# A change to a kernel

A Trainium2 kernel in raw Bass. Each change is traced through the code before it is run; then its result is given, and at the end why.

## The inputs

From the reference program:

~~~python
kernel_name = 'mk_xattn_ffn_d1_seqx_r2_1e09b0'
~~~

The reference program's inputs, by name, type and shape:

~~~text
x: float32 [32, 512, 512]
ctx_1024: float32 [32, 512, 512]
L0_xattn_igate_w: float32 [8, 1536]
L0_xattn_igate_b: float32 [8]
L0_xattn_fgate_w: float32 [8, 1536]
L0_xattn_fgate_b: float32 [8]
L0_xattn_out_w: float32 [512]
L0_ffn_attn_mask: bool [2048, 2048]
L0_ffn_Wg: float32 [512, 16]
L0_ffn_Wq: float32 [16, 512, 64]
L0_ffn_bq: float32 [16, 64]
L0_ffn_Wkv: float32 [16, 512, 128]
L0_ffn_bkv: float32 [16, 128]
L0_ffn_Wo: float32 [16, 64, 512]
L0_ffn_bo: float32 [512]
L0_ffn_ln_g: float32 [512]
L0_ffn_ln_b: float32 [512]
~~~

## The kernel

This version passes the check below. Parts that the changes do not touch are left out, as marked.

~~~python
from contextlib import ExitStack
import concourse.bass as bass
from concourse import mybir
ALU = mybir.AluOpType
ACT = mybir.ActivationFunctionType
AX = mybir.AxisListType
F32 = mybir.dt.float32
BF16 = mybir.dt.bfloat16
P = 128
MASKED = -1.0e30
LOWEST = -3.0e38
LN_EPS = 1e-5
DEN_EPS = 1e-6
class Batch:
    def __init__(self, pair, rest):
        self.pair, self.rest, self.parity = pair, rest, rest % 2
        self.number = pair * 2 + rest
        self.half = pair + rest // 2
    def __add__(self, n):
        return Batch(self.pair, self.rest + n)
class Signal:
    def __init__(self, sem, per, unit=1):
        self.sem, self.per, self.unit = sem, per, unit
    def at(self, batch, k):
        return batch.number * (self.per * self.unit) + k * self.unit
def wait(eng, signal, batch, k):
    value = signal.at(batch, k)
    if not (isinstance(value, int) and value <= 0):
        eng.wait_ge(signal.sem, value)
def hold(eng, carrier):
    eng.sem_inc(carrier, 1)
def walk(eng, nb, iteration, ahead=1):
    def one(pair, rest, full=False):
# ... lines 34 to 48 left out
def lagged(prev, cur, v):
    return (cur, v) if v >= 0 else (prev, v + 4)
def recurrence_stage(nc, scope, nb, args, x1_dram, keep):
    x, ctx, consts, gate_w, gate_b, out_w, wg = args
    S, E = x.shape[1:]
    NC = S // P
    KC = E // P
    NH = 8
    DH = E // NH
    V = DH + 1
    NE = wg.shape[2]
    NG = 2 * NH
    GC = NG + NH
    probs_all, stat_all = keep
    def sb(name, shape, dt=F32):
        return scope.enter_context(nc.sbuf_tensor("rec_" + name, shape, dt))
    def psum(name, shape, dt=F32):
        return scope.enter_context(nc.psum_tensor("rec_" + name, shape, dt))
    def signal(name, per, unit=1):
        return Signal(scope.enter_context(nc.semaphore("rec_" + name)), per, unit)
    xr = sb("x_ring", [P, 4 * NC, E])
    cin = [sb(f"ctx{p}", [P, NC, E]) for p in range(2)]
    xh = sb("x_hat", [P, NC, E])
    qt = [sb(f"q_t{p}", [P, KC, S]) for p in range(2)]
    kt = [sb(f"k_t{p}", [P, KC, S]) for p in range(2)]
    v1 = [sb(f"v_one{p}", [P, NC, NH, V]) for p in range(2)]
    kw = sb("k_weighted", [P, NC - 1, NH, DH])
# ... lines 76 to 80 left out
    hn = [sb(f"hn{i}", [P, NH, DH]) for i in range(2)]
    state = sb("state", [P, 4, V])
    decay = sb("decay", [P, NC, 4])
    decayed = sb("decayed", [P, 4, V])
    yn = sb("y", [P, NC, E])
    yt = sb("y_t", [P, KC, NC, P])
    ident = sb("ident", [P, P])
    triu = sb("triu", [P, P])
    ones = sb("ones", [P, P])
    lastrow = sb("lastrow", [P, P])
    cb = sb("consts_bf", [P, 5 + 16, P], BF16)
    gw_in = sb("gate_w_in", [P, 3, KC, NG])
    gq = sb("gate_q", [P, KC, GC])
    gk = sb("gate_k", [P, KC, GC])
    gb = sb("gate_bias", [P, GC])
    w8 = sb("out_w8", [P, E])
    wr = sb("router_w", [P, KC, NE])
    mhalf = sb("minus_half", [P, NH])
    gates = sb("gates", [P, NC, GC])
    absf = sb("abs_f", [P, NC, NH])
    lnf = sb("ln_f", [P, NC, NH])
    logf = sb("log_f", [P, NC, NH])
    cums = sb("cums", [P, NC, NH])
    gm = sb("gm", [P, 2, NC, NH])
    rest1 = sb("rest1", [P, 2, NC, NH])
    grow = sb("g_rows", [NH, S])
    mrow = sb("m_rows", [NH, S])
    mcol = sb("m_cols", [P, NC, NH])
    mend = sb("m_end", [P, NC, NH])
    exarg = sb("ex_arg", [P, 4, NC, NH])
    ex = [sb(f"ex{p}", [P, 4, NC, NH]) for p in range(2)]
    rin = sb("rows_in", [P, NC, 2, 4, NH], BF16)
    rows = [sb(f"rows{p}", [P, S], BF16) for p in range(2)]
    xstat = sb("x_stat", [P, NC, 6])
    xagg = sb("x_agg", [P, NC, 2])
    xve = sb("x_ve", [P, NC])
    xrn = sb("x_rn", [P, NC, 2])
    ystat = sb("y_stat", [P, NC, 6])
    yagg = sb("y_agg", [P, NC, 2])
    yve = sb("y_ve", [P, NC])
    yrn = [sb(f"y_rn{p}", [P, NC, 2]) for p in range(2)]
    den = [sb(f"den{i}", [P, NH]) for i in range(2)]
    ssum = [sb(f"ssum{i}", [P, NH]) for i in range(2)]
    harg = [sb(f"harg{i}", [P, NH]) for i in range(2)]
    hrs = [sb(f"hrs{i}", [P, NH]) for i in range(2)]
    logit = sb("logit", [P, NC, NE])
# ... lines 127 to 133 left out
    o2_ps = psum("o2_ps", [P, 4 * P])
    u_ps = psum("u_ps", [P, 4 * P])
    tp_ps = psum("tp_ps", [P, 4 * P])
    sm_ps = psum("sm_ps", [P, 4 * P])
    x_in = [[signal(f"x_in{p}{c}", 1, 16) for c in range(NC)] for p in range(2)]
    c_in = [[signal(f"c_in{p}{c}", 1, 16) for c in range(NC)] for p in range(2)]
    x1_st = [[signal(f"x1_st{p}{c}", 1, 16) for c in range(NC)] for p in range(2)]
    const_in = signal("const_in", 1)
# ... lines 142 to 148 stand in the diff
    x_hat = signal("x_hat_done", NC)
    a_tp = signal("a_tp", 2 * NC)
    a_ev = signal("a_ev", 2 * NC)
    sm_full = signal("sm_full", 6)
    sm_read = signal("sm_read", 6)
    a_link = signal("a_link", 4)
    absd = signal("absd", 1)
    splus_t = signal("splus_t", 1)
    splus = signal("splus", 1)
    logfd = signal("logfd", 1)
    g_done = signal("g_done", 1)
    m_done = signal("m_done", 1)
    rin_done = signal("rin_done", 1)
    exarg_done = signal("exarg_done", 1)
    ex_done = signal("ex_done", 1)
    v1_done = signal("v1_done", NC)
    kw_done = signal("kw_done", NC - 1)
# ... lines 166 to 169 left out
    o1_full = signal("o1_full", 8)
    o2_full = signal("o2_full", 6)
    u_full = signal("u_full", 6)
    t_done = signal("t_done", 6)
    num_done = signal("num_done", 8)
    st_done = signal("st_done", 6)
    std_done = signal("std_done", 2)
    dec_done = signal("dec_done", 1)
    den_link = signal("den_link", 5 * NC)
    sq_done = signal("sq_done", NC)
    harg_done = signal("harg_done", NC)
    hrs_done = signal("hrs_done", NC)
    hn_done = signal("hn_done", NC)
    hw_done = signal("hw_done", NC)
    x1_done = signal("x1_done", NC)
    y_var = signal("y_var", NC)
    y_tmp = signal("y_tmp", 2 * NC)
    y_rs = signal("y_rs", NC)
# ... lines 188 to 204 stand in the diff
    def dram_tile(t, batch, c):
        n = batch.number
        rowsl = slice(c * P, (c + 1) * P)
        return t[n, rowsl, :] if isinstance(n, int) else t[bass.ds(n, 1), rowsl, :].rearrange("a p e -> (a p) e")
    block = scope.enter_context(nc.Block())
    @block.sync
    def _(sp):
        for dst, src in ((ident, consts[0]), (triu, consts[1]), (ones, consts[2]), (lastrow, consts[3])):
            sp.dma_start(dst[:], src).then_inc(const_in.sem, 16)
# ... lines 214 to 216 left out
        sp.dma_start(wr[:], wg).then_inc(const_in.sem, 16)
# ... lines 218 to 221 left out
        def load_x(batch, c):
            old = batch + -4
# ... lines 224 to 227 left out
            if not isinstance(batch.number, int) or before.number >= 0:
                wait(sp, x_var, before, c + 1)
                hold(sp, carrier["sp"])
            if not isinstance(batch.number, int) or old.number >= 0:
                sp.wait_ge(x1_st[p][c].sem, (old.half + 1) * 16)
            hold(sp, carrier["sp"])
            sp.dma_start(ring(batch, c), dram_tile(x, batch, c)).then_inc(x_in[p][c].sem, 16)
        def load_ctx(batch, c):
            p = batch.parity
            old = batch + -2
            if c < NC - 1:
                wait(sp, kw_done, old, c + 1)
                hold(sp, carrier["sp"])
# ... lines 241 to 247 stand in the diff
            wait(sp, x1_done, batch, c + 1)
            hold(sp, carrier["sp"])
            sp.dma_start(dram_tile(x1_dram, batch, c), ring(batch, c)).then_inc(x1_st[batch.parity][c].sem, 16)
        def iteration(prev, cur, nxt, after):
            if after is not None:
                for c in range(NC):
                    load_x(after, c)
# ... lines 255 to 261 left out
        walk(sp, nb, iteration, ahead=2)
        for p in range(2):
            for c in range(NC):
                sp.wait_ge(x1_st[p][c].sem, 16 * (nb // 2))
    @block.gpsimd
    def _(pool):
        for p in range(2):
            nc.gpsimd.memset(v1[p][:], 1.0)
            nc.gpsimd.memset(rows[p][:], 0.0)
        nc.gpsimd.memset(rin[:], 0.0)
        nc.gpsimd.memset(exarg[:], 0.0)
# ... lines 273 to 333 stand in the diff
        pe.wait_ge(const_in.sem, 16 * NLOADS)
        pe.wait_ge(setup.sem, NSETUP)
        pe.wait_ge(ones_set.sem, 1)
        ident_bf, mask_bf = cb[:, 0, :], cb[:, 1:5, :]
        sel_g = cb[:, 5:13, :]
        sel_m = cb[:, 13:21, :]
        def begin_small(batch, k):
            b = batch
            if k > 1:
                wait(pe, sm_read, b, k - 1)
            else:
                wait(pe, sm_read, b + -1, 6)
            hold(pe, carrier["pe"])
        def transposes(src, c):
# ... lines 348 to 421 stand in the diff
                    else:
                        wait(pe, r_ev, prev + -1, NC)
                else:
# ... lines 425 to 434 stand in the diff
            o = l_ps[u % 2]
            if u == 0:
                wait(pe, sm_read, cur, 6)
            wait(pe, d_done, cur, u - 1)
            nc.tensor.matmul(o[:], ident_bf, mask_bf.rearrange("p k s -> p (k s)"), start=True, stop=False)
            cols = rows[p][:, c * P:(c + 1) * P]
            nc.tensor.matmul(o[:], cols, sel_g[:, 4 * e:4 * e + 4, :].rearrange("p k s -> p (k s)"),
                             start=False, stop=False)
            for k in range(4):
                mm = nc.tensor.matmul(o[:, k * P:(k + 1) * P], sel_m[:, 4 * e + k, :], cols, start=False, stop=(k == 3))
            mm.then_inc(l_full.sem, 1)
        def scores(cur, u):
            c, e = divmod(u, 2)
            p, r, t = cur.parity, slice(DH * e, DH * (e + 1)), slice(c * P, (c + 1) * P)
            wait(pe, c_done, cur, u)
            for k in range(4):
                mm = nc.tensor.matmul(s_ps[:, k * P:(k + 1) * P], kt[p][r, k, t], qt[p][r, k, t], start=True, stop=True)
            mm.then_inc(s_full.sem, 1)
        def products(b, u):
            c, e = divmod(u, 2)
            p, r, t = b.parity, slice(DH * e, DH * (e + 1)), slice(c * P, (c + 1) * P)
            wait(pe, c_done, b, u + 1)
            wait(pe, num_done, b, u)
            if e == 0:
                wait(pe, v1_done, b, c + 1)
            for k in range(4):
                mm = nc.tensor.matmul(o1_ps[:, k * V:(k + 1) * V], cmat[u % 2][:, k * P:(k + 1) * P],
                                      v1[p][:, c, 2 * k + e, :], start=True, stop=True)
            mm.then_inc(o1_full.sem, 1)
            if c > 0:
                wait(pe, st_done, b, u - 1)
                wait(pe, t_done, b, u - 2)
                for k in range(4):
                    mm = nc.tensor.matmul(o2_ps[:, k * V:(k + 1) * V], qt[p][r, k, t], state[r, k, :],
                                          start=True, stop=True)
                mm.then_inc(o2_full.sem, 1)
            if c < NC - 1:
                if e == 0:
                    wait(pe, kw_done, b, c + 1)
                wait(pe, st_done, b, u)
                for k in range(4):
                    mm = nc.tensor.matmul(u_ps[r, k * V:(k + 1) * V], kw[:, c, 2 * k + e, :], v1[p][:, c, 2 * k + e, :],
                                          start=True, stop=True)
# ... lines 478 to 493 stand in the diff
        act.wait_ge(setup.sem, NSETUP)
        def normalise(batch, c, rs, rn, src, dst, done):
            wait(act, rs, batch, c + 1)
            hold(act, carrier["act"])
# ... lines 498 to 521 stand in the diff
                nc.scalar.activation(lnf[:], lnf[:], ACT.Ln, bias=1.0).then_inc(splus.sem, 1)
            if nxt is not None and s == 15:
                wait(act, exarg_done, nxt, 1)
# ... lines 525 to 542 stand in the diff
                        wait(act, r_tp, b + -1, c + 1)
                        normalise(b, c, y_rs, yrn[b.parity], ring(b, c), yn, y_done)
                slot(2 * u + 1, prev, cur, nxt)
                if u % 2 == 0:
                    b, c = lagged(prev, cur, (u - 2) // 2)
                    if b is not None:
                        wait(act, num_done, b, 2 * c + 2)
                        wait(act, harg_done, b, c)
                        nc.scalar.activation(sq[:], num[c % 2][:, :, 0:DH], ACT.Square).then_inc(sq_done.sem, 1)
                if u == 7 and prev is not None:
                    wait(act, lsub_done, prev, 1)
                    nc.scalar.activation(lexp[:], logit[:], ACT.Exp).then_inc(lexp_done.sem, 1)
        walk(act, nb, iteration)
    @block.vector
    def _(dve):
        vec = nc.vector
# ... lines 559 to 573 left out
        def moments(batch, c, src, stat, agg, tmp, var):
            hold(dve, carrier["dve"])
            vec.bn_stats(stat[:, c, :], src).then_inc(tmp.sem, 1)
            wait(dve, tmp, batch, c + 1)
            hold(dve, carrier["dve"])
            vec.bn_aggr(agg[:, c, :], stat[:, c, :]).then_inc(var.sem, 1)
        def read_small(batch, k):
            wait(dve, sm_full, batch, k)
        def link(ins, sig, batch, k):
            ins.then_inc(sig.sem, 1)
# ... lines 584 to 591 stand in the diff
                    vec.tensor_tensor(gates[:], sm_ps[:, 0:NC * GC].rearrange("p (c g) -> p c g", c=NC),
                                      gb[:].unsqueeze(1).broadcast_to([P, NC, GC]), ALU.add).then_inc(sm_read.sem, 1)
                    wait(dve, sm_read, nxt, 1)
                    f = gates[:, :, NH:NG]
                    vec.scalar_tensor_tensor(absf[:], f, -1.0, f, ALU.mult, ALU.max).then_inc(absd.sem, 1)
                elif k == 2:
                    vec.tensor_copy(cums[:].rearrange(flat), sm_ps[:, 0:NC * NH]).then_inc(sm_read.sem, 1)
                    wait(dve, sm_read, nxt, 2)
                    vec.tensor_tensor(gm[:, 0], gates[:, :, 0:NH], cums[:], ALU.subtract).then_inc(g_done.sem, 1)
                elif k == 3:
                    vec.tensor_copy(grow[:], sm_ps[0:NH, :]).then_inc(sm_read.sem, 1)
                    wait(dve, sm_read, nxt, 3)
                    vec.tensor_tensor_scan(mrow[:], grow[:], grow[:], LOWEST, ALU.max, ALU.max
                                           ).then_inc(m_done.sem, 1)
                elif k == 4:
# ... lines 607 to 610 left out
                    link(vec.tensor_tensor(rest1[:], gm[:], rin[:, :, :, 0, :].rearrange("p c a h -> p a c h"),
                                           ALU.subtract), a_link, nxt, 3)
                    link(vec.tensor_copy(rin[:, :, :, 1, :], rest1[:].rearrange("p a c h -> p c a h")), a_link, nxt, 4)
                    vec.tensor_tensor(rin[:, :, :, 2, :], rest1[:].rearrange("p a c h -> p c a h"),
                                      rin[:, :, :, 1, :], ALU.subtract).then_inc(rin_done.sem, 1)
                elif k == 5:
                    vec.tensor_copy(mend[:].rearrange(flat), sm_ps[:, 0:NC * NH]).then_inc(sm_read.sem, 1)
                    wait(dve, sm_read, nxt, 5)
                    wait(dve, ex_done, nxt + -1, 1)
                    vec.tensor_tensor(exarg[:, 0, 1:NC], mend[:, 0:NC - 1], mcol[:, 1:NC], ALU.subtract)
                    vec.tensor_tensor(exarg[:, 1], gm[:, 0], mend[:], ALU.subtract)
                    vec.scalar_tensor_tensor(exarg[:, 2].rearrange(flat), cums[:].rearrange(flat), -1.0,
                                             mcol[:].rearrange(flat), ALU.mult, ALU.subtract)
# ... lines 624 to 642 stand in the diff
            n = prev.number
            wait(dve, y_rs, prev, NC)
            vec.tensor_copy(stat_all[:, :, :, n] if isinstance(n, int) else
                            stat_all[:, :, :, bass.ds(n, 1)].rearrange("p j c b -> p j (c b)"),
                            yrn[prev.parity][:].rearrange("p c j -> p j c"))
            wait(dve, lexp_done, prev, 1)
            link(vec.tensor_reduce(lsum[:], lexp[:], AX.X, ALU.add), rt_link, prev, 2)
            link(vec.reciprocal(lrec[:], lsum[:]), rt_link, prev, 3)
            vec.tensor_tensor(probs_all[:, :, :, n] if isinstance(n, int) else
                              probs_all[:, :, :, bass.ds(n, 1)].rearrange("p c h b -> p c (h b)"),
                              lexp[:], lrec[:].unsqueeze(2).broadcast_to([P, NC, NE]), ALU.mult)
        def log_forget(nxt):
            wait(dve, splus, nxt, 1)
            vec.scalar_tensor_tensor(logf[:], gates[:, :, NH:NG], 0.0, lnf[:], ALU.min, ALU.subtract
                                     ).then_inc(logfd.sem, 1)
        def weigh(cur, u):
            wait(dve, s_full, cur, u + 1)
            wait(dve, d_done, cur, u + 1)
            wait(dve, o1_full, cur, u - 1)
            vec.tensor_tensor(cmat[u % 2][:], s_ps[:], dmat[u % 2][:], ALU.mult).then_inc(c_done.sem, 1)
        def gather_products(b, u):
            c, e = divmod(u, 2)
            r = slice(DH * e, DH * (e + 1))
            n = num[c % 2][:].rearrange("p (k e) d -> p e k d", e=2)[:, e]
            o1 = o1_ps[:, 0:4 * V].rearrange("p (k d) -> p k d", k=4)
            if c > 0:
                wait(dve, o2_full, b, u - 1)
                em = ex[b.parity][:, 0, c, e::2].unsqueeze(2).broadcast_to([P, 4, V])
                vec.tensor_tensor(inter[:], o2_ps[:, 0:4 * V].rearrange("p (k d) -> p k d", k=4), em, ALU.mult
                                  ).then_inc(t_done.sem, 1)
                wait(dve, o1_full, b, u + 1)
                wait(dve, t_done, b, u - 1)
                vec.tensor_tensor(n, o1, inter[:], ALU.add).then_inc(num_done.sem, 1)
            else:
                wait(dve, o1_full, b, u + 1)
                vec.tensor_copy(n, o1).then_inc(num_done.sem, 1)
            if c < NC - 1:
                up = u_ps[r, 0:4 * V].rearrange("p (k d) -> p k d", k=4)
                wait(dve, u_full, b, u + 1)
                if c == 0:
                    wait(dve, o2_full, b + -1, 6)
                    vec.tensor_copy(state[r], up).then_inc(st_done.sem, 1)
                else:
                    wait(dve, std_done, b, c)
                    vec.tensor_tensor(state[r], decayed[r], up, ALU.add).then_inc(st_done.sem, 1)
        def denominators(b, c):
# ... lines 689 to 695 left out
            link(vec.tensor_tensor(den[i][:], den[i][:], den[i][:], ALU.mult), den_link, b, 5 * c + 4)
        def variances(b, c):
            i = c % 2
            wait(dve, sq_done, b, c + 1)
            link(vec.tensor_reduce(ssum[i][:], sq[:], AX.X, ALU.add), den_link, b, 5 * c + 5)
            vec.scalar_tensor_tensor(harg[i][:], den[i][:], DH * LN_EPS, ssum[i][:], ALU.mult, ALU.add
                                     ).then_inc(harg_done.sem, 1)
        def head_norm(b, c):
            i = c % 2
            wait(dve, hrs_done, b, c + 1)
            wait(dve, x1_done, b, c - 1)
            vec.tensor_tensor(hn[i][:], num[i][:, :, 0:DH], hrs[i][:].unsqueeze(2).broadcast_to([P, NH, DH]),
# ... lines 708 to 713 stand in the diff
                        r = slice(DH * e, DH * (e + 1))
                        ins = vec.tensor_copy(decay[r], ex[cur.parity][r, 3, :, e::2])
                    ins.then_inc(dec_done.sem, 1)
                if u % 2 == 1:
# ... lines 718 to 750 stand in the diff
        self.number = number
class Credit(Signal):
    def __init__(self, sem, per, credit, unit=1):
        super().__init__(sem, per, unit)
        self.credit = credit
    def at(self, step, k):
# ... lines 757 to 759 left out
        self.NB, self.S, self.E, self.NE, self.DH = NB, S, E, NE, DH
# ... lines 761 to 763 left out
        self.NC = S // P
        self.T = P // self.G
        self.KC = E // P
        assert self.PK == NB and self.TOP == 2 and self.T % 8 == 0
def routing_tables(nc, scope, z, keep, tables, consts):
    probs_all, stat_all = keep
    idxp, statp, tokid, ident = tables
    C2 = z.NC * z.NE
    def sb(name, shape, dt=F32):
        return scope.enter_context(nc.sbuf_tensor("top_" + name, shape, dt))
    def sem(name):
        return scope.enter_context(nc.semaphore("top_" + name))
# ... lines 776 to 783 left out
    st_ps = scope.enter_context(nc.psum_tensor("st_ps", [P, 4 * P], F32))
# ... lines 785 to 793 left out
        vec = nc.vector
# ... lines 795 to 819 left out
    def _(pe):
        pe.wait_ge(const_in, 48)
        pe.wait_ge(idx_done, 1)
        for c in range(z.NC):
            for g in range(z.G):
                o, rows, rhs = slice(c * z.T, (c + 1) * z.T), slice(g * z.NB, (g + 1) * z.NB), slice(g * z.T, (g + 1) * z.T)
                nc.tensor.matmul(ip_ps[rows, o], idx[:, c * z.NE:(c + 1) * z.NE, :].rearrange("p h i -> p (h i)"),
                                 ident[:, rhs], start=True, stop=True)
                for j in range(2):
                    oj = slice(j * z.NC * z.T + c * z.T, j * z.NC * z.T + (c + 1) * z.T)
                    mm = nc.tensor.matmul(st_ps[rows, oj], stat_all[:, j, c, :], ident[:, rhs], start=True, stop=True)
        mm.then_inc(tab_full, 1)
def attention_logits(nc, scope, z, x1_dram, wqkv, bqkv, tables, vall, att):
    idxp, statp, tokid, ident = tables
    W3 = 3 * z.DH
    DH = z.DH
    def sb(name, shape, dt=F32):
        return scope.enter_context(nc.sbuf_tensor("log_" + name, shape, dt))
    def psum(name):
        return scope.enter_context(nc.psum_tensor("log_" + name, [P, 4 * P], F32))
    def sem(name):
        return scope.enter_context(nc.semaphore("log_" + name))
# ... lines 842 to 853 left out
    NQ = z.T // 4
    w_in = sem("w_in")
    x_in = [Signal(sem(f"x1q_in{i}"), 1, 64) for i in range(2)]
# ... lines 857 to 875 left out
        dst = gt[:].rearrange("p k h (g t) -> p k g h t", g=z.G)[:, :, :, :, bass.ds(t, 1)].rearrange(
            "p k g h t -> p k g (h t)")
# ... lines 878 to 913 left out
        vec = nc.vector
# ... lines 915 to 994 left out
    ident = tables[3]
# ... lines 996 to 999 left out
    ones = scope.enter_context(nc.sbuf_tensor("ones2", [P, P], F32))
# ... lines 1001 to 1011 left out
        vec = nc.vector
# ... lines 1013 to 1017 left out
        flat = att[:].rearrange("p c k -> p (c k)")
# ... lines 1019 to 1042 left out
def output_stage(nc, scope, z, x1_dram, ao_dram, out, wo_in, vecs, tables, vall, att):
    idxp, statp, tokid, ident = tables
    DH, E = z.DH, z.E
    HP = z.NE // 2
    def sb(name, shape, dt=F32):
        return scope.enter_context(nc.sbuf_tensor("out_" + name, shape, dt))
    def psum(name):
        return scope.enter_context(nc.psum_tensor("out_" + name, [P, 4 * P], F32))
    def sem(name):
        return scope.enter_context(nc.semaphore("out_" + name))
# ... lines 1053 to 1056 left out
    mhalf = sb("mhalf2", [P, 1])
# ... lines 1058 to 1070 left out
    agg = [sb(f"zagg{i}", [P, 2]) for i in range(2)]
    ve = [sb(f"zve{i}", [P, 1]) for i in range(2)]
# ... lines 1073 to 1077 left out
    carrier = {e: sem("carrier_" + e) for e in ("pool", "dve")}
# ... lines 1079 to 1088 left out
    x_in = [Signal(sem(f"x2_in{i}"), NQ // 2, 16 * z.G) for i in range(2)]
# ... lines 1090 to 1130 left out
        for dst, src in ((wo, wo_in), (bo, vecs[0]), (lg, vecs[1]), (lb, vecs[2])):
# ... lines 1132 to 1239 left out
        vec = nc.vector
# ... lines 1241 to 1286 left out
    NB, S, E = x.shape
    NE = wg.shape[2]
# ... lines 1289 to 1295 left out
        ident = sb(kept, "ident2", [P, P])
# ... lines 1297 to 1345 left out
    rows = lambda v: np.ascontiguousarray(np.broadcast_to(v, (P,) + v.shape))
    wg, wq, wkv, wo = a["L0_ffn_Wg"], a["L0_ffn_Wq"], a["L0_ffn_Wkv"], a["L0_ffn_Wo"]
    E, NE = wg.shape
    DH = wq.shape[2]
# ... lines 1350 to 1370 left out
~~~

## The check

Each version is built for the chip and then run in the instruction-level simulator with its race detector on. The run must end, and the outputs must be finite and agree with the reference within bounds. A version can fail by a data race, a semaphore race, a deadlock, NaN or inf, wrong values, a read of memory that it has not written, or a refusal by the build. The simulator fills memory that was never written with NaN and refuses most reads of bytes that still belong to an earlier tile. The race detector takes semaphore waits and drains, with what follows from them, as order. Queue order serves between TensorE's matmuls and transposes, except in the row-tile case below; on another engine it does not order a compute instruction's write after an earlier compute instruction's read, whatever the distance. It also counts as data races, when nothing orders them, two engines on one PSUM bank and 32-partition quadrant, reads included; two matmuls from different row tiles of one tiling mode into one bank and quadrant; and two Pool instructions in which different Q7 cores both read or both write the same 16 partitions, the cores being counted from each operand's start partition. A wait on an engine's compute instruction covers its earlier compute instructions. Most reads of SBUF or PSUM bytes last written under another tensor's name are refused, padding included.

## Change 1, to the kernel above

~~~diff
--- before.py
+++ after.py
@@ -142,7 +142,7 @@
     setup = signal("setup", 1)
     ones_set = signal("ones_set", 1)
     x_var = signal("x_var", NC)
-    x_tmp = signal("x_tmp", 2 * NC)
+    x_tmp = signal("x_tmp", 4)
     x_link = signal("x_link", NC)
     y_link = signal("y_link", NC)
     x_rs = signal("x_rs", NC)
@@ -188,17 +188,17 @@
     y_done = signal("y_done", NC)
     r_tp = signal("r_tp", NC)
     r_ev = signal("r_ev", NC)
+    rt_full = signal("rt_full", NC)
+    rt_read = signal("rt_read", 1)
     rt_link = signal("rt_link", 3)
     lsub_done = signal("lsub_done", 1)
     lexp_done = signal("lexp_done", 1)
     carrier = {e: signal("carrier_" + e, 1).sem for e in ("sp", "pool", "pe", "act", "dve")}
     NLOADS, NSETUP = 10, 9
-    def sm_group(batch, k):
-        return batch, k
-    def router_group(prev, nxt):
-        if nxt is not None:
-            return nxt, 6
-        return Batch(0, nb), prev.rest - (nb - 3)
+    RT0 = 4 * P - NC * NE
+    CTX, XHAT, YT = 0, 4, 9
+    SMALL = {8: 1, 10: 2, 11: 3, 13: 4, 14: 5, 15: 6}
+    TILES = {**{CTX + c: ("ctx", c) for c in range(NC)}, **{XHAT + c: ("x_hat", c) for c in range(NC)}}
     def ring(batch, c):
         slot = (batch.number % 4) * NC + c
         return xr[:, slot, :] if isinstance(slot, int) else xr[:, bass.ds(slot, 1), :].rearrange("p a e -> p (a e)")
@@ -241,7 +241,7 @@
             if not isinstance(batch.number, int) or old.number >= 0:
                 wait(sp, v1_done, old, c + 1)
                 hold(sp, carrier["sp"])
-                wait(sp, a_tp, old, 2 * c + 2)
+                wait(sp, a_tp, old, c + 1)
             hold(sp, carrier["sp"])
             sp.dma_start(cin[p][:, c, :], dram_tile(ctx, batch, c)).then_inc(c_in[p][c].sem, 16)
         def store(batch, c):
@@ -273,61 +273,64 @@
         nc.gpsimd.memset(mhalf[:], -0.5).then_inc(ones_set.sem, 1)
         pool.wait_ge(ones_set.sem, 1)
         pool.wait_ge(setup.sem, NSETUP)
-        def rsqrt_pair(batch, c, var, tmp, agg, ve, rn, done):
-            wait(pool, var, batch, c + 1)
+        def rsqrt(batch, k, var, tmp, done, tiles, agg, ve, rn):
+            lo, hi = tiles.start, tiles.stop
+            wait(pool, var, batch, hi)
             hold(pool, carrier["pool"])
-            nc.gpsimd.tensor_scalar(ve[:, c:c + 1], agg[:, c, 1:2], LN_EPS, None, ALU.add).then_inc(tmp.sem, 1)
-            wait(pool, tmp, batch, 2 * c + 1)
-            nc.gpsimd.tensor_tensor(rn[:, c, 0:1], ve[:, c:c + 1], mhalf[:, 0:1], ALU.pow).then_inc(tmp.sem, 1)
-            wait(pool, tmp, batch, 2 * c + 2)
+            nc.gpsimd.tensor_scalar(ve[:, lo:hi], agg[:, lo:hi, 1], LN_EPS, None, ALU.add).then_inc(tmp.sem, 1)
+            wait(pool, tmp, batch, 2 * k - 1)
+            nc.gpsimd.tensor_tensor(rn[:, lo:hi, 0], ve[:, lo:hi], mhalf[:, 0:hi - lo], ALU.pow).then_inc(tmp.sem, 1)
+            wait(pool, tmp, batch, 2 * k)
             hold(pool, carrier["pool"])
-            nc.gpsimd.tensor_scalar(rn[:, c, 1:2], agg[:, c, 0:1], rn[:, c, 0:1], -1.0,
-                                    ALU.mult, ALU.mult).then_inc(done.sem, 1)
+            for c in range(lo, hi):
+                nc.gpsimd.tensor_scalar(rn[:, c, 1:2], agg[:, c, 0:1], rn[:, c, 0:1], -1.0,
+                                        ALU.mult, ALU.mult).then_inc(done.sem, 1)
+        def values(batch, c):
+            if c == 0:
+                wait(pool, sm_read, batch, 1)
+                wait(pool, o1_full, batch + -2, 8)
+            mean = gates[:, c, NG:GC].unsqueeze(2).broadcast_to([P, NH, DH])
+            nc.gpsimd.tensor_tensor(v1[batch.parity][:, c, :, 0:DH],
+                                    cin[batch.parity][:, c, :].rearrange("p (h d) -> p h d", h=NH),
+                                    mean, ALU.subtract).then_inc(v1_done.sem, 1)
         def iteration(prev, cur, nxt, after):
             for u in range(8):
-                if u % 2 == 1:
-                    b, c = lagged(prev, cur, (u - 3) // 2)
+                c, e = divmod(u, 2)
+                if cur is not None and e == 0 and c < NC - 1:
+                    if c == 0:
+                        wait(pool, u_full, cur + -1, 6)
+                    wait(pool, ex_done, cur, 1)
+                    w = ex[cur.parity][:, 1, c, :].unsqueeze(2).broadcast_to([P, NH, DH])
+                    nc.gpsimd.tensor_tensor(kw[:, c], cin[cur.parity][:, c, :].rearrange("p (h d) -> p h d", h=NH),
+                                            w, ALU.mult).then_inc(kw_done.sem, 1)
+                if e == 1:
+                    b, t = lagged(prev, cur, (u - 5) // 2)
                     if b is not None:
-                        wait(pool, harg_done, b, c + 1)
-                        nc.gpsimd.tensor_tensor(hrs[c % 2][:], harg[c % 2][:], mhalf[:], ALU.pow
+                        rsqrt(b, t + 1, y_var, y_tmp, y_rs, slice(t, t + 1), yagg, yve, yrn[b.parity])
+                    b, t = lagged(prev, cur, (u - 3) // 2)
+                    if b is not None:
+                        wait(pool, harg_done, b, t + 1)
+                        nc.gpsimd.tensor_tensor(hrs[t % 2][:], harg[t % 2][:], mhalf[:], ALU.pow
                                                 ).then_inc(hrs_done.sem, 1)
-                if nxt is not None and u < NC:
-                    rsqrt_pair(nxt, u, x_var, x_tmp, xagg, xve, xrn, x_rs)
-                if u % 2 == 0:
-                    b, c = lagged(prev, cur, (u - 4) // 2)
+                if nxt is not None and u in (1, 2):
+                    rsqrt(nxt, u, x_var, x_tmp, x_rs, slice(2 * u - 2, 2 * u), xagg, xve, xrn)
+                if e == 0:
+                    b, t = lagged(prev, cur, (u - 4) // 2)
                     if b is not None:
-                        h = hn[c % 2][:].rearrange("p h d -> p (h d)")
-                        wait(pool, hn_done, b, c + 1)
+                        h = hn[t % 2][:].rearrange("p h d -> p (h d)")
+                        wait(pool, hn_done, b, t + 1)
                         nc.gpsimd.tensor_tensor(h, h, w8[:], ALU.mult).then_inc(hw_done.sem, 1)
-                        wait(pool, hw_done, b, c + 1)
-                        nc.gpsimd.tensor_tensor(ring(b, c), ring(b, c), h, ALU.add).then_inc(x1_done.sem, 1)
-                if u % 2 == 1:
-                    b, c = lagged(prev, cur, (u - 5) // 2)
-                    if b is not None:
-                        rsqrt_pair(b, c, y_var, y_tmp, yagg, yve, yrn[b.parity], y_rs)
-                if cur is not None:
-                    c, e = divmod(u, 2)
-                    if e == 0 and c < NC - 1:
-                        if c == 0:
-                            wait(pool, u_full, cur + -1, 6)
-                        wait(pool, ex_done, cur, 1)
-                        w = ex[cur.parity][:, 1, c, :].unsqueeze(2).broadcast_to([P, NH, DH])
-                        nc.gpsimd.tensor_tensor(kw[:, c], cin[cur.parity][:, c, :].rearrange("p (h d) -> p h d", h=NH),
-                                                w, ALU.mult).then_inc(kw_done.sem, 1)
-                    if e == 0 and 1 <= c < NC - 1:
-                        wait(pool, st_done, cur, 2 * c)
-                        wait(pool, dec_done, cur, 1)
-                        dec = decay[:, c, :].unsqueeze(2).broadcast_to([P, 4, V])
-                        nc.gpsimd.tensor_tensor(decayed[:], state[:], dec, ALU.mult).then_inc(std_done.sem, 1)
-                if nxt is not None and u >= 6:
-                    for c in (2 * (u - 6), 2 * (u - 6) + 1):
-                        if c == 0:
-                            wait(pool, sm_read, nxt, 1)
-                            wait(pool, o1_full, nxt + -2, 8)
-                        mean = gates[:, c, NG:GC].unsqueeze(2).broadcast_to([P, NH, DH])
-                        nc.gpsimd.tensor_tensor(v1[nxt.parity][:, c, :, 0:DH],
-                                                cin[nxt.parity][:, c, :].rearrange("p (h d) -> p h d", h=NH),
-                                                mean, ALU.subtract).then_inc(v1_done.sem, 1)
+                        wait(pool, hw_done, b, t + 1)
+                        nc.gpsimd.tensor_tensor(ring(b, t), ring(b, t), h, ALU.add).then_inc(x1_done.sem, 1)
+                if cur is not None and e == 0 and 1 <= c < NC - 1:
+                    wait(pool, st_done, cur, 2 * c)
+                    wait(pool, dec_done, cur, 1)
+                    dec = decay[:, c, :].unsqueeze(2).broadcast_to([P, 4, V])
+                    nc.gpsimd.tensor_tensor(decayed[:], state[:], dec, ALU.mult).then_inc(std_done.sem, 1)
+                if cur is not None and u in (1, 3):
+                    values(cur, (u + 3) // 2)
+                if nxt is not None and u in (6, 7):
+                    values(nxt, u - 6)
         walk(pool, nb, iteration)
     @block.tensor
     def _(pe):
@@ -348,74 +351,78 @@
             for k in range(KC):
                 mm = nc.tensor.transpose(tp_ps[:, k * P:(k + 1) * P], src[:, c, k * P:(k + 1) * P], ident[:])
             return mm
-        def router_logits(prev):
-            wait(pe, r_ev, prev, NC)
-            for c in range(NC):
-                for k in range(KC):
-                    mm = nc.tensor.matmul(sm_ps[:, 256 + c * NE:256 + (c + 1) * NE], yt[:, k, c, :], wr[:, k, :],
-                                          start=(k == 0), stop=(k == KC - 1))
-            return mm
+        def tile_gates(batch, c):
+            if c == 0:
+                begin_small(batch, 1)
+            wait(pe, a_ev, batch, NC + c + 1)
+            hold(pe, carrier["pe"])
+            p, o = batch.parity, sm_ps[:, c * GC:(c + 1) * GC]
+            for kc in range(KC):
+                nc.tensor.matmul(o, qt[p][:, kc, c * P:(c + 1) * P], gq[:, kc, :], start=(kc == 0), stop=False)
+            for kc in range(KC):
+                mm = nc.tensor.matmul(o, kt[p][:, kc, c * P:(c + 1) * P], gk[:, kc, :],
+                                      start=False, stop=(kc == KC - 1))
+            if c == NC - 1:
+                mm.then_inc(sm_full.sem, 1)
+        def small_group(nxt, k):
+            begin_small(nxt, k)
+            if k == 2:
+                wait(pe, logfd, nxt, 1)
+                lf = logf[:].rearrange("p c h -> p (c h)")
+                nc.tensor.matmul(sm_ps[:, 0:NC * NH], triu[:], lf, start=True, stop=False)
+                for d in range(1, NC):
+                    mm = nc.tensor.matmul(sm_ps[:, d * NH:NC * NH], ones[:], lf[:, 0:(NC - d) * NH],
+                                          start=False, stop=(d == NC - 1))
+            elif k == 3:
+                wait(pe, g_done, nxt, 1)
+                for c in range(NC):
+                    mm = nc.tensor.transpose(sm_ps[0:NH, c * P:(c + 1) * P], gm[:, 0, c, :], ident[:])
+            elif k == 4:
+                wait(pe, m_done, nxt, 1)
+                hold(pe, carrier["pe"])
+                for c in range(NC):
+                    mm = nc.tensor.transpose(sm_ps[:, c * NH:(c + 1) * NH], mrow[:, c * P:(c + 1) * P],
+                                             ident[0:NH, 0:NH])
+            elif k == 5:
+                mm = nc.tensor.matmul(sm_ps[:, 0:NC * NH], lastrow[:], mcol[:].rearrange("p c h -> p (c h)"),
+                                      start=True, stop=True)
+            elif k == 6:
+                wait(pe, rin_done, nxt, 1)
+                hold(pe, carrier["pe"])
+                o = sm_ps[0:64, 0:256].bitcast(BF16)
+                for c in range(NC):
+                    mm = nc.tensor.transpose(o[:, c * P:(c + 1) * P],
+                                             rin[:, c].rearrange("p a b h -> p (a b h)"), ident_bf)
+            mm.then_inc(sm_full.sem, 1)
+        def router_logits(prev, c):
+            if c == 0:
+                wait(pe, rt_read, prev + -1, 1)
+            wait(pe, r_ev, prev, c + 1)
+            hold(pe, carrier["pe"])
+            for k in range(KC):
+                mm = nc.tensor.matmul(o2_ps[:, RT0 + c * NE:RT0 + (c + 1) * NE], yt[:, k, c, :], wr[:, k, :],
+                                      start=(k == 0), stop=(k == KC - 1))
+            mm.then_inc(rt_full.sem, 1)
         def slot(s, prev, cur, nxt):
-            if nxt is not None and 2 <= s < 10:
-                c, kind = divmod(s - 2, 2)
+            if nxt is not None and s in TILES:
+                kind, c = TILES[s]
                 p = nxt.parity
-                k = s - 2
-                if k == 0:
+                if s == 0:
                     wait(pe, r_ev, nxt + -3, NC)
                 else:
-                    wait(pe, a_ev, nxt, k)
-                if kind == 0:
+                    wait(pe, a_ev, nxt, s)
+                if kind == "x_hat":
                     wait(pe, x_hat, nxt, c + 1)
                     transposes(xh, c).then_inc(a_tp.sem, 1)
                 else:
                     pe.wait_ge(c_in[p][c].sem, (nxt.half + 1) * 16)
                     transposes(cin[p], c).then_inc(a_tp.sem, 1)
-            if nxt is not None and s >= 10:
-                p = nxt.parity
-                k = s - 9
-                begin_small(nxt, k)
-                if k == 1:
-                    wait(pe, a_ev, nxt, 2 * NC)
-                    for c in range(NC):
-                        o = sm_ps[:, c * GC:(c + 1) * GC]
-                        for kc in range(KC):
-                            nc.tensor.matmul(o, qt[p][:, kc, c * P:(c + 1) * P], gq[:, kc, :],
-                                             start=(kc == 0), stop=False)
-                        for kc in range(KC):
-                            mm = nc.tensor.matmul(o, kt[p][:, kc, c * P:(c + 1) * P], gk[:, kc, :],
-                                                  start=False, stop=(kc == KC - 1))
-                elif k == 2:
-                    wait(pe, logfd, nxt, 1)
-                    lf = logf[:].rearrange("p c h -> p (c h)")
-                    nc.tensor.matmul(sm_ps[:, 0:NC * NH], triu[:], lf, start=True, stop=False)
-                    for d in range(1, NC):
-                        mm = nc.tensor.matmul(sm_ps[:, d * NH:NC * NH], ones[:], lf[:, 0:(NC - d) * NH],
-                                              start=False, stop=(d == NC - 1))
-                elif k == 3:
-                    wait(pe, g_done, nxt, 1)
-                    for c in range(NC):
-                        mm = nc.tensor.transpose(sm_ps[0:NH, c * P:(c + 1) * P], gm[:, 0, c, :], ident[:])
-                elif k == 4:
-                    wait(pe, m_done, nxt, 1)
-                    hold(pe, carrier["pe"])
-                    for c in range(NC):
-                        mm = nc.tensor.transpose(sm_ps[:, c * NH:(c + 1) * NH], mrow[:, c * P:(c + 1) * P],
-                                                 ident[0:NH, 0:NH])
-                elif k == 5:
-                    mm = nc.tensor.matmul(sm_ps[:, 0:NC * NH], lastrow[:], mcol[:].rearrange("p c h -> p (c h)"),
-                                          start=True, stop=True)
-                elif k == 6:
-                    wait(pe, rin_done, nxt, 1)
-                    hold(pe, carrier["pe"])
-                    o = sm_ps[0:64, 0:256].bitcast(BF16)
-                    for c in range(NC):
-                        mm = nc.tensor.transpose(o[:, c * P:(c + 1) * P],
-                                                 rin[:, c].rearrange("p a b h -> p (a b h)"), ident_bf)
-                    if prev is not None:
-                        mm = router_logits(prev)
-                mm.then_inc(sm_full.sem, 1)
-            if prev is not None and 10 <= s < 14:
-                c = s - 10
+            if nxt is not None and 0 <= s - XHAT - 1 < NC:
+                tile_gates(nxt, s - XHAT - 1)
+            if nxt is not None and SMALL.get(s, 0) > 1:
+                small_group(nxt, SMALL[s])
+            if prev is not None and 0 <= s - YT < NC:
+                c = s - YT
                 if c == 0:
                     if nxt is not None:
                         wait(pe, a_ev, nxt, 2 * NC)
@@ -425,10 +432,8 @@
                     wait(pe, r_ev, prev, c)
                 wait(pe, y_done, prev, c + 1)
                 transposes(yn, c).then_inc(r_tp.sem, 1)
-            if prev is not None and nxt is None and s == 15:
-                gb_, gk_ = router_group(prev, None)
-                begin_small(gb_, gk_)
-                router_logits(prev).then_inc(sm_full.sem, 1)
+            if prev is not None and 0 <= s - YT - 1 < NC:
+                router_logits(prev, s - YT - 1)
         def log_d(cur, u):
             c, e = divmod(u, 2)
             p = cur.parity
@@ -478,16 +483,22 @@
                 mm.then_inc(u_full.sem, 1)
         def iteration(prev, cur, nxt, after):
             for u in range(8):
-                if cur is not None:
-                    log_d(cur, u)
-                slot(2 * u, prev, cur, nxt)
-                if cur is not None:
-                    scores(cur, u)
-                if u > 0 and cur is not None:
-                    products(cur, u - 1)
-                if u == 0 and prev is not None:
-                    products(prev, 7)
+                if u == 0:
+                    if prev is not None:
+                        products(prev, 7)
+                    slot(0, prev, cur, nxt)
+                    if cur is not None:
+                        log_d(cur, 0)
+                        scores(cur, 0)
+                else:
+                    if cur is not None:
+                        scores(cur, u)
+                    slot(2 * u, prev, cur, nxt)
+                    if cur is not None:
+                        products(cur, u - 1)
                 slot(2 * u + 1, prev, cur, nxt)
+                if u < 7 and cur is not None:
+                    log_d(cur, u + 1)
         walk(pe, nb, iteration)
     @block.scalar
     def _(act):
@@ -498,24 +509,19 @@
             nc.scalar.activation(dst[:, c, :], src, ACT.Identity, bias=rn[:, c, 1:2], scale=rn[:, c, 0:1]
                                  ).then_inc(done.sem, 1)
         def slot(s, prev, cur, nxt):
-            if nxt is not None and 2 <= s < 10:
-                c, kind = divmod(s - 2, 2)
-                dst = (qt if kind == 0 else kt)[nxt.parity][:, :, c * P:(c + 1) * P]
-                wait(act, a_tp, nxt, s - 1)
+            if nxt is not None and s in TILES:
+                kind, c = TILES[s]
+                dst = (qt if kind == "x_hat" else kt)[nxt.parity][:, :, c * P:(c + 1) * P]
+                wait(act, a_tp, nxt, s + 1)
                 nc.scalar.activation(dst, tp_ps[:].rearrange("p (k s) -> p k s", k=KC), ACT.Copy,
-                                     scale=(DH ** -0.5 if kind == 0 else 1.0)).then_inc(a_ev.sem, 1)
-            if prev is not None and 10 <= s < 14:
-                c = s - 10
-                if c == 0:
-                    old = prev + -1
-                    gb_, gk_ = router_group(old, nxt + -1 if nxt is not None else
-                                            (Batch(0, nb - 1) if prev.rest == nb - 2 else None))
-                    if not (isinstance(old.number, int) and old.number < 0):
-                        wait(act, sm_full, gb_, gk_)
+                                     scale=(DH ** -0.5 if kind == "x_hat" else 1.0)).then_inc(a_ev.sem, 1)
+            if prev is not None and 0 <= s - YT < NC:
+                c = s - YT
+                wait(act, rt_full, prev + -1, c + 1)
                 wait(act, r_tp, prev, c + 1)
                 nc.scalar.activation(yt[:, :, c, :], tp_ps[:].rearrange("p (k s) -> p k s", k=KC), ACT.Copy
                                      ).then_inc(r_ev.sem, 1)
-            if nxt is not None and s == 10:
+            if nxt is not None and SMALL.get(s) == 1:
                 wait(act, absd, nxt, 1)
                 nc.scalar.activation(lnf[:], absf[:], ACT.Exp, scale=-1.0).then_inc(splus_t.sem, 1)
                 wait(act, splus_t, nxt, 1)
@@ -525,18 +531,18 @@
                 nc.scalar.activation(ex[nxt.parity][:], exarg[:], ACT.Exp).then_inc(ex_done.sem, 1)
         def iteration(prev, cur, nxt, after):
             for u in range(8):
-                if prev is not None and u == 0:
-                    pass
-                if nxt is not None and u < NC:
-                    if u == 0:
-                        pass
-                    wait(act, a_tp, nxt + -1, 2 * u + 1)
-                    normalise(nxt, u, x_rs, xrn, ring(nxt, u), xh, x_hat)
+                if u == 0:
+                    slot(0, prev, cur, nxt)
                 if cur is not None:
                     wait(act, l_full, cur, u + 1)
                     wait(act, c_done, cur, u - 1)
                     nc.scalar.activation(dmat[u % 2][:], l_ps[u % 2][:], ACT.Exp).then_inc(d_done.sem, 1)
-                slot(2 * u, prev, cur, nxt)
+                if u > 0:
+                    slot(2 * u, prev, cur, nxt)
+                if nxt is not None and u in (1, 2):
+                    for c in (2 * u - 2, 2 * u - 1):
+                        wait(act, a_tp, nxt + -1, NC + c + 1)
+                        normalise(nxt, c, x_rs, xrn, ring(nxt, c), xh, x_hat)
                 if u % 2 == 1:
                     b, c = lagged(prev, cur, (u - 5) // 2)
                     if b is not None:
@@ -584,8 +590,8 @@
             wait(dve, sig, batch, k)
         flat = "p c h -> p (c h)"
         def gates_step(s, nxt, prev):
-            if nxt is not None and s >= 10:
-                k = s - 9
+            if nxt is not None and s in SMALL:
+                k = SMALL[s]
                 read_small(nxt, k)
                 if k == 1:
                     wait(dve, v1_done, nxt + -1, NC)
@@ -624,19 +630,13 @@
                     vec.tensor_tensor(exarg[:, 3, 1:NC], mend[:, 0:NC - 1], mend[:, 1:NC], ALU.subtract
                                       ).then_inc(exarg_done.sem, 1)
                 elif k == 6:
-                    ins = vec.tensor_copy(rows[nxt.parity][0:64, :], sm_ps[0:64, 0:256].bitcast(BF16))
-                    if prev is not None:
-                        read_router(prev, nxt, 6)
-                    else:
-                        ins.then_inc(sm_read.sem, 1)
-            if nxt is None and prev is not None and s == 15:
-                gb_, gk_ = router_group(prev, None)
-                read_small(gb_, gk_)
-                read_router(prev, gb_, gk_)
-        def read_router(prev, gb_, gk_):
+                    vec.tensor_copy(rows[nxt.parity][0:64, :], sm_ps[0:64, 0:256].bitcast(BF16)
+                                    ).then_inc(sm_read.sem, 1)
+        def read_router(prev):
             wait(dve, lexp_done, prev + -1, 1)
-            vec.tensor_copy(logit[:].rearrange(flat), sm_ps[:, 256:256 + NC * NE]).then_inc(sm_read.sem, 1)
-            wait(dve, sm_read, gb_, gk_)
+            wait(dve, rt_full, prev, NC)
+            vec.tensor_copy(logit[:].rearrange(flat), o2_ps[:, RT0:RT0 + NC * NE]).then_inc(rt_read.sem, 1)
+            wait(dve, rt_read, prev, 1)
             link(vec.tensor_reduce(lmax[:], logit[:], AX.X, ALU.max), rt_link, prev, 1)
             vec.tensor_tensor(logit[:], logit[:], lmax[:].unsqueeze(2).broadcast_to([P, NC, NE]), ALU.subtract
                               ).then_inc(lsub_done.sem, 1)
@@ -708,6 +708,10 @@
                               ALU.mult).then_inc(hn_done.sem, 1)
         def iteration(prev, cur, nxt, after):
             for u in range(8):
+                if u == 0 and prev is not None:
+                    gather_products(prev, 7)
+                if cur is not None:
+                    weigh(cur, u)
                 if u == 0 and cur is not None:
                     wait(dve, ex_done, cur, 1)
                     for e in range(2):
@@ -718,33 +722,32 @@
                     b, c = lagged(prev, cur, (u - 3) // 2)
                     if b is not None:
                         variances(b, c)
-                if nxt is not None and u < NC:
-                    dve.wait_ge(x_in[nxt.parity][u].sem, (nxt.half + 1) * 16)
-                    wait(dve, x_hat, nxt + -1, u + 1)
-                    moments(nxt, u, ring(nxt, u), xstat, xagg, x_link, x_var)
                 gates_step(2 * u, nxt, prev)
-                if cur is not None:
-                    weigh(cur, u)
                 if u > 0 and cur is not None:
                     gather_products(cur, u - 1)
-                if u == 0 and prev is not None:
-                    gather_products(prev, 7)
+                if nxt is not None and u == 4:
+                    log_forget(nxt)
+                gates_step(2 * u + 1, nxt, prev)
                 if u % 2 == 0:
                     b, c = lagged(prev, cur, (u - 2) // 2)
                     if b is not None:
                         denominators(b, c)
-                if nxt is not None and u == 5:
-                    log_forget(nxt)
-                if u % 2 == 1:
-                    b, c = lagged(prev, cur, (u - 5) // 2)
+                    b, c = lagged(prev, cur, (u - 4) // 2)
                     if b is not None:
                         wait(dve, x1_done, b, c + 1)
                         wait(dve, y_done, b + -1, c + 1)
                         moments(b, c, ring(b, c), ystat, yagg, y_link, y_var)
+                else:
                     b, c = lagged(prev, cur, (u - 3) // 2)
                     if b is not None:
                         head_norm(b, c)
-                gates_step(2 * u + 1, nxt, prev)
+                if nxt is not None and u < 2:
+                    for c in (2 * u, 2 * u + 1):
+                        dve.wait_ge(x_in[nxt.parity][c].sem, (nxt.half + 1) * 16)
+                        wait(dve, x_hat, nxt + -1, c + 1)
+                        moments(nxt, c, ring(nxt, c), xstat, xagg, x_link, x_var)
+                if u == 7 and prev is not None:
+                    read_router(prev)
         walk(dve, nb, iteration)
 class Step:
     def __init__(self, number):
~~~

### Trace

1. The hunks in order.
 - Signals: `x_tmp` goes from 2·NC to 4 per batch. `rt_full` (NC) and `rt_read` (1) are new. `sm_group` and `router_group` go. `RT0`, `TILES` and `SMALL` arrive.
 - SP: the ctx reload waits `a_tp` at c+1.
 - Pool: x rsqrt is done in two pairs; `values` moves to u=6,7 (tiles 0,1) and u=1,3 of the next trip (tiles 2,3).
 - PE: `tile_gates` per tile, `small_group`, and `router_logits` per tile into `o2_ps` columns from RT0; the trip is reordered.
 - ACT: slots renumbered; x normalise in pairs at u=1,2.
 - DVE: `read_router` now reads `o2_ps` at u=7; the order of `weigh`, `gather_products(prev, 7)`, moments and the rest changes.

2. Signals. Rsqrt for x has k=1,2 and raises `x_tmp` to 2k per group, so 4 per batch. It waits 2k-1 and 2k: 1,2,3,4. `x_rs` still gets one increment per tile, four in all. For y, `y_tmp` stays 2·NC with k=t+1, values 1 to 8. The counts agree.

3. SP: is `a_tp(old, c+1)` the right reader? TILES puts ctx tiles at slots 0 to 3 and x_hat at 4 to 7, so the ctx transpose of tile c is increment c+1. The wait covers it. Pool's read of `cin` in `values` is covered by `v1_done(old, c+1)`. It closes.

4. Pool x path: at u=1 it waits `x_var(nxt, 2)`; DVE makes moments 0,1 at the end of u=0 and 2,3 at u=1. ACT normalises 0,1 at u=1 and 2,3 at u=2 after slot 4. PE needs `x_hat` 1 at slot 4 and 3 at slot 6. No cycle appears. The overwrite of `xh` by the next batch waits `a_tp(nxt-1, NC+c+1)`, the x_hat transpose of tile c, which is right.

5. Can `gates` be overwritten before `values(cur, 2)` and `values(cur, 3)` read it? These run at u=1 and u=3. DVE writes gates for nxt at s=8, after `wait(dve, v1_done, nxt + -1, NC)`. Closed. products at c=2 (u=4) wait `v1_done(cur, 3)`, made at Pool u=1. Closed.

6. Small groups. `tile_gates` runs at slots 5 to 8, each after `a_ev` NC+c+1; ACT makes that in slot 4+c. sm_full k=1 comes at slot 8, and DVE reads it in `gates_step(8)`. absd lets ACT run splus at slot 8; DVE's `log_forget` at u=4 gives logfd; PE's k=2 at slot 10 waits it. The ACT work in between, slot 9, needs r_tp from PE slot 9, which comes before slot 10. Groups 3 to 6 at slots 11, 13, 14 and 15 follow in the same order on DVE. No deadlock is seen.

7. `router_logits` now shares `o2_ps`, shape [P, 512] fp32: one 2 KiB bank. The products use columns 0:4·V; the router uses the last NC·NE. The columns are meant to be disjoint, but the bank and all four quadrants are shared. The Trainium skill's PSUM page says that a collision goes by bank and quadrant, not address, even at disjoint columns. The question: is each router matmul ordered against DVE's reads of `o2_ps` in `gather_products(cur, u)` for c>0?

8. Slot 10 (u=5) first, tile 0, with prev, cur and nxt present. The last o2 matmuls issued are products(cur, 3), in u=4. DVE reads them in gather_products(cur, 3), also u=4. PE slot 10 runs `small_group(nxt, 2)` before the router: `wait(pe, logfd, nxt, 1)`. DVE runs `log_forget(nxt)` just after gather_products(cur, 3), so that wait covers the read. Slot 10 closes while nxt exists.

9. Slot 11 (u=5), tile 1. PE order: scores(cur, 5), slot 10, products(cur, 4), slot 11. products(cur, 4) has c=2, so it writes o2 and does `mm.then_inc(o2_full.sem, 1)`, making o2_full 3. DVE in gather_products(cur, 4) waits o2_full u-1=3 and runs `vec.tensor_tensor(inter[:], o2_ps[:, 0:4 * V]...` with t_done 3. PE goes on to slot 11. Its waits from here are these:
 - in products(cur, 4) itself, `t_done` u-2=2 and `st_done` 3 before the o2 matmul, then `st_done` 4 before the u matmul: all from gather 3 or earlier;
 - small_group(nxt, 3): `sm_read` 2 and `g_done`, both issued in DVE's `gates_step(10)`, which precedes gather_products(cur, 4) on DVE;
 - the yn transpose of tile 2: `r_ev(prev, 2)` and `y_done(prev, 3)`;
 - router_logits(prev, 1): `rt_read(prev-1)` and `r_ev(prev, 2)`.

10. Does any of these carry DVE's gather 4 through ACT? `r_ev(prev, 2)` is ACT's slot 10. Before it ACT waited, at the end of u=4, `wait(act, num_done, b, 2 * c + 2)` with b=cur, c=1: num_done 4, which is gather 3. At u=5 it waited l_full 6 and `c_done(cur, 4)`. None reaches t_done 3 or num_done 5. `y_done(prev, 3)` is ACT's normalise at u=1 of this trip, far earlier.

11. Could the order run the other way, DVE reading only after the router matmul? DVE first waits `rt_full` in `read_router` at u=7, long after gather 4. Before gather 4 it waits only o2_full 3, met before slot 11. So PE's write of router columns and DVE's read of product columns, in one bank and all quadrants, are unordered. Queue order on PE does not help, since the other party is DVE. Both become ready from the same o2_full point, so overlap is also likely in time.

12. The same gap recurs. At slot 13 (u=6), after products(cur, 5), the wait is `m_done` or earlier from `gates_step(11)`, which precedes gather 5 on DVE. On the trip with nxt None, prev=nb-2 and cur=nb-1, slot 10 loses its logfd wait too: scores(cur, 5) waits c_done 5, that is weigh(cur, 4), before gather 3. Further faults of the same kind, none needed.

13. DVE's `read_router(prev)` at u=7 waits rt_full(prev, 4), and on PE products(cur, 6) at slot 14's trip writes only o2 columns 0:260 after t_done. The logit copy from `o2_ps` comes after gather 6 on DVE. On PE the next o2 write, products(cur, 7), follows at u=0 of the next trip, with `st_done(b, 6)` and `t_done(b, 5)`. t_done 5 is gather 6, before the logit copy, so that matmul is also unordered with the read of the router columns in the same bank.

14. Weighing. No deadlock or missing write was found ahead of this, and the first trip with both prev and cur (prev=0, cur=1) already has slot 11. The router matmul of tile 1 against DVE's read of products 4 is certain to be unordered on every schedule, and the detector counts one bank and quadrant, reads included. The forecast is a PSUM bank data race on `o2_ps`.

Verdict before the run: it fails with a data race (chance of passing: 4 in 100).

### Result

The version failed with a data race.

~~~text
PsumBankConflict: PSUM bank conflict (core 0): DVE READ(rec_o2_ps) and the earlier PE WRITE(rec_o2_ps) both use PSUM bank 4, partitions 0-31, and nothing orders them: the earlier instruction is PE instruction #524 and engine DVE is only synchronized with PE instructions through #510.
Prior Instruction I-2188 :  PE Matmult out=[dt.float32@rec_o2_ps_set+464:[[512, 128], [1, 16]]] in=[dt.float32@rec_router_w_set+16:[[64, 128], [1, 16]], dt.float32@rec_y_t_set+640:[[2048, 128], [1, 128]]] start_tensor_calc=False stop_tensor_calc=False tile_size=(128, 128) tile_position=(0, 0) 
Current Instruction I-5285 : DVE TensorTensor wait:S[rec_o2_full]>=9 out=[dt.float32@rec_inter_set:[[260, 128], [1, 260]]] in=[dt.float32@rec_o2_ps_set:[[512, 128], [1, 260]], dt.float32@rec_ex1_set+16:[[128, 128], [2, 4], [0, 65]]] op=AluOpType.mult  update:S[rec_t_done]++1
~~~

## Trying a fix

Step 9 found this. PE #524 writes `rec_o2_ps` column 464, so it is `router_logits(prev, 1)` in slot 11. The DVE read at `o2_full` >= 9 is gather 4 of batch 1, synchronized only through #510. The router needs `t_done` of the latest products; by step 13, products 7 also needs `rt_read`.

~~~diff
--- before.py
+++ after.py
@@ -434,4 +434,6 @@
                 transposes(yn, c).then_inc(r_tp.sem, 1)
             if prev is not None and 0 <= s - YT - 1 < NC:
+                if cur is not None:
+                    wait(pe, t_done, cur, (s - 5) // 2)
                 router_logits(prev, s - YT - 1)
         def log_d(cur, u):
@@ -470,4 +472,6 @@
                 wait(pe, st_done, b, u - 1)
                 wait(pe, t_done, b, u - 2)
+                if u == 7:
+                    wait(pe, rt_read, b + -1, 1)
                 for k in range(4):
                     mm = nc.tensor.matmul(o2_ps[:, k * V:(k + 1) * V], qt[p][r, k, t], state[r, k, :],
~~~

Slots 10 to 13 now wait for `t_done` 2, 3, 3, 4, the reads of products 3, 4, 4, 5; later gathers wait `o2_full`, which follows the router matmuls. Products 7 waits for the previous batch's logit copy. With `cur` None, `r_ev` already follows gather 7 through `y_rs` and `y_var`. The new waits need only DVE work fed by earlier PE instructions, so no cycle is seen. The remaining risk is a fault hidden in the reordered trip or in left-out lines. Chance of passing: 84 in 100.

The patched version passed the check.

The run confirms that the patch cures the fault (the patched version was not run on a chip). While `nxt` exists, slot 10's wait adds nothing, as `logfd` covers gather 3; no run tested the tail's waits or the `rt_read` wait alone. Given up is the overlap of router tiles with DVE's product reads. Issuing each tile in `products`, behind its `t_done` wait and ahead of its `o2_ps` matmuls, would be another place while `cur` exists; that was not run.

## Why change 1 failed

The rule comes from the message and from the PSUM page of the Trainium skill: a PE write beside a DVE read collides by bank and quadrant, with `PSUM_COLLISION` and mostly wrong data read. The hazard is a chip's too, where the two accesses overlap in time. Before the change the router used `sm_ps`, inside group 6, or with `nxt` None in a group of its own, behind `begin_small`, and `o2_ps` held products alone.

The trace in hindsight. Steps 9 and 10 decided it, with the very pair that failed. Step 9 is false in giving `router_logits(prev, 1)` a wait on `rt_read(prev-1)`, which the code makes only under `if c == 0:`, and its list of waits leaves out `c_done` 5, `num_done` 4, `v1_done` 3 and `kw_done` 3 in `products(cur, 4)`; none of these carries gather 4, so the conclusion stands.

Step 11 is false in "Before gather 4 it waits only o2_full 3": in that trip DVE also waits, among others, `s_full` 6, `d_done` 6, `o1_full` 4 and, in `gates_step(10)`, `sm_full` 2, all met without slot 11's router matmul. Also false there is "Both become ready from the same o2_full point": the router matmul waits on `r_ev` and the small group's signals, not `o2_full`.

No run showed the slot 13, tail and logit-copy conflicts of steps 12 and 13; the patched version orders all three. Nothing decisive rested on left-out lines.

To carry over. When a change moves a matmul output into spare columns of a PSUM bank that another engine uses, check that every PE write to that bank, the moved ones and those already there, is ordered by waits or drains, or what follows from them, against each access of the other engine to the same bank and quadrant, whatever the columns.
